# A change to a kernel

A Trainium2 kernel in raw Bass. Each change is traced through the code before it is run; then its result is given, and at the end why.

## The inputs

From the reference program:

~~~python
kernel_name = 'mk_flamingo_gated_d4_seqx_r4_3864b2'
~~~

The reference program's inputs, by name, type and shape:

~~~text
x: float32 [8, 256, 512]
ctx_2048: float32 [8, 256, 512]
g_xattn: float32 [4]
g_ffn: float32 [4]
L0_xattn_w: float32 [512]
L0_xattn_u: float32 [512]
L0_ffn_w_gate_up: float32 [2816, 512]
L0_ffn_w_down: float32 [512, 1408]
L0_ffn_norm_weight: float32 [512]
L1_xattn_Wq: float32 [512, 512]
L1_xattn_Wg: float32 [512, 512]
L1_xattn_bg: float32 [512]
L1_xattn_Wkv: float32 [1024, 512]
L1_xattn_Wo: float32 [512, 512]
L1_ffn_ln_gamma: float32 [512]
L1_ffn_ln_beta: float32 [512]
L1_ffn_spline_bases: float32 [64, 8, 16]
L1_ffn_spline_slopes: float32 [64, 8, 16]
L1_ffn_output_scale: float32 [64]
L2_xattn_time_decay: float32 [512]
L2_xattn_time_first: float32 [512]
L2_ffn_router_w: float32 [8, 512]
L2_ffn_down_w: float32 [8, 16, 512]
L2_ffn_up_w: float32 [8, 512, 16]
L3_xattn_decay: float32 []
L3_xattn_W_in: float32 [512, 512]
L3_xattn_b_in: float32 [512]
L3_xattn_W_out: float32 [512, 512]
L3_xattn_b_out: float32 [512]
L3_xattn_gamma: float32 [512]
L3_xattn_beta: float32 [512]
L3_ffn_Wq: float32 [512, 512]
L3_ffn_keys: float32 [4, 128, 2, 64]
L3_ffn_e_down: float32 [4096, 512]
L3_ffn_e_up: float32 [4096, 512]
~~~

## The kernel

This version passes the check below. Parts that the changes do not touch are left out, as marked.

~~~python
from contextlib import ExitStack
import concourse.bass as bass
from concourse import mybir
ALU = mybir.AluOpType
ACT = mybir.ActivationFunctionType
F32 = mybir.dt.float32
BF16 = mybir.dt.bfloat16
F32R = mybir.dt.float32r
U32 = mybir.dt.uint32
AX = mybir.AxisListType
P = 128
B, T, D = 8, 256, 512
N = B * T
NT = N // P
DC = D // P
TB = T // P
LN_EPS = 1e-5
# ... lines 18 to 21 left out
def here(i, h):
    return 2 * i + h + 3
def before(i, h):
    return 2 * i + h + 1
def both(i):
    return 2 * i + 4
class Phase:
# ... lines 29 to 31 left out
        self.sems, self.before = [], Phase.last
    def sb(self, name, shape, dt=F32):
        return self.ctx.enter_context(self.nc.sbuf_tensor(f"{self.name}_{name}", shape, dt))
    def ps(self, name, shape, dt=F32):
        return self.ctx.enter_context(self.nc.psum_tensor(f"{self.name}_{name}", shape, dt))
    def sem(self, name):
        s = self.held.enter_context(self.nc.semaphore(f"{self.name}_{name}"))
        self.sems.append(s)
        return s
    pair_sem = sem
# ... lines 42 to 48 left out
                def _(sp):
                    for s in self.sems:
                        sp.sem_clear(s)
# ... lines 52 to 59 left out
def count_from_two(eng, *sems):
    for s in sems:
        eng.sem_inc(s, 2)
def row_stats(dve, stats, m, var, w1, w2, step, at):
    dve.tensor_tensor(w1, stats[:, :, 1], stats[:, :, 4], ALU.add).then_inc(step, 1)
    dve.tensor_tensor(w2, stats[:, :, 1], stats[:, :, 4], ALU.subtract).then_inc(step, 1)
    dve.tensor_tensor(var, stats[:, :, 2], stats[:, :, 5], ALU.add).then_inc(step, 1)
    dve.wait_ge(step, at + 3)
    dve.tensor_scalar(m, w1, 0.5, None, ALU.mult).then_inc(step, 1)
    dve.scalar_tensor_tensor(w2, w2, 0.25, w2, ALU.mult, ALU.mult).then_inc(step, 1)
    dve.wait_ge(step, at + 5)
    dve.scalar_tensor_tensor(var, var, 1.0 / D, w2, ALU.mult, ALU.add).then_inc(step, 1)
    return at + 6
def rsqrt(dve, act_ask, act_said, asked, out, a, root, w, step, at):
    dve.wait_ge(step, at)
    dve.sem_inc(act_ask, 1)
    dve.wait_ge(act_said, asked)
    dve.reciprocal(out, root).then_inc(step, 1)
    dve.wait_ge(step, at + 1)
    dve.tensor_tensor(w, out, out, ALU.mult).then_inc(step, 1)
    dve.wait_ge(step, at + 2)
    dve.tensor_tensor(w, w, a, ALU.mult).then_inc(step, 1)
    dve.wait_ge(step, at + 3)
    dve.tensor_scalar(w, w, -0.5, 1.5, ALU.mult, ALU.add).then_inc(step, 1)
    dve.wait_ge(step, at + 4)
    dve.tensor_tensor(out, out, w, ALU.mult).then_inc(step, 1)
    return at + 5
# ... lines 87 to 97 left out
def wkv_phase(nc, R, A, name, gate, w_name, u_name, KV=None, rows_dram=None, raw=None):
    ph = Phase(nc, name)
    first = KV is not None
    X, ident, tg, stats = R["X"], R["ident"], R["tg"], R["stats"]
# ... lines 102 to 105 left out
    m, var, rstd, w1, w2, nm = (ph.sb(n, [P, NT]) for n in ("m", "var", "rstd", "w1", "w2", "nm"))
    root = w2 if first else ph.sb("root", [P, NT])
# ... lines 108 to 116 left out
    wu_in, v_in = ph.sem("wu_in"), [ph.sem(f"v_in{k}") for k in range(3)]
    step, var_ready, lnv_ready, rooted, nm_ready = (ph.sem(n) for n in ("step", "var", "lnv", "rooted", "nm"))
# ... lines 119 to 121 left out
    t_ready, m_ready, y_ready, yT_ready, x_ready = (ph.sem(n) for n in ("t", "mr", "y", "yT", "x"))
    own = not first
    if own:
        rowsum, part = ph.sb("rowsum", [P, NT]), ph.sb("part", [P, 1])
        dev = [ph.sb(f"dev{j}", [P, D], BF16) for j in range(TB)]
        part_made, mean_ready, dev_ready = ph.sem("part"), ph.sem("mean"), ph.sem("dev")
# ... lines 128 to 157 left out
    block = ph.start()
# ... lines 159 to 331 left out
    def _(act):
# ... lines 333 to 386 left out
        def deviate(b):
            act.wait_ge(mean_ready, b + 1)
            for j in range(TB):
# ... lines 390 to 392 left out
                act.activation(dev[j][:, :], X[:, t, :], ACT.Square, scale=-1.0, bias=stats[:, t, 1:2],
                               accum_out=stats[:, t, 2:3]).then_inc(dev_ready, 1)
# ... lines 395 to 494 left out
    def _(pool):
        if first:
# ... lines 497 to 499 left out
            pool.affine_select(out=ident[:, :], in_=ident[:, :], compare_op=ALU.not_equal, fill=1.0, base=0,
                               pattern=[[-1, P]], channel_multiplier=1).then_inc(zeroed, 1)
# ... lines 502 to 507 left out
        if own:
            pool.memset(part[:, :], 1.0 / D).then_inc(part_made, 1)
            pool.wait_ge(part_made, 1)
            for b in range(B if first else B - 1):
                pool.wait_ge(x_ready, TB * (b + 1))
                ts = slice(TB * b, TB * (b + 1))
# ... lines 514 to 516 left out
    def _(dve):
# ... lines 518 to 609 left out
        def add_to_x(b):
            for j in range(TB):
                t = TB * b + j
                dve.wait_ge(yT_ready, t + 1)
                dve.scalar_tensor_tensor(X[:, t, :], y_ps[j][:, :, :].rearrange("p c n -> p (c n)"),
                                         ntg[:, 0:1], X[:, t, :], ALU.mult, ALU.add).then_inc(x_ready, 1)
            for j in range(TB):
                t = TB * b + j
                dve.wait_ge(x_ready, t + 1)
                dve.bn_stats(stats[:, t, :], X[:, t, :])
# ... lines 620 to 682 left out
def ternary_phase(nc, R, A, wgu_q, holes, unit, wgu, wd, sums):
    ph = Phase(nc, "ternary")
    F = A["L0_ffn_w_downT"].shape[0]
    FC = F // P
    tot, scale = ph.sb("tot", [P, 2]), ph.sb("scale", [P, 2])
    s_ps = ph.ps("s_ps", [P, 35])
    added, step = ph.sem("added"), ph.sem("step")
    scaled, clipped, rounded, done, kept = (ph.sem(n) for n in ("scaled", "clipped", "rounded", "done", "kept"))
    block = ph.start()
# ... lines 692 to 697 left out
    def _(pe):
        ph.tidy(pe)
        pe.matmul(s_ps[:, :], lhsT=R["ones"][:, :], rhs=sums[:, :], start=True, stop=True).then_inc(added, 1)
    @block.scalar
    def _(act):
        act.wait_ge(step, 5)
        for w, _, k in parts[own:]:
            act.activation(w, w, ACT.Identity, scale=scale[:, k:k + 1], bias=R["magic"][:, 0:1]).then_inc(scaled, 1)
        for n, (w, q, _) in enumerate(parts[own:]):
            act.wait_ge(clipped, n + 1)
            if n == 2:
                act.wait_ge(done, 1)
            elif n:
                act.wait_ge(kept, 2 if n > 2 else 1)
            act.activation(q, w, ACT.Identity, bias=R["magic"][:, 1:2]).then_inc(done, 1)
# ... lines 713 to 745 left out
def bitnet_phase(nc, R, A, wgu_q, wd_q, unit, hq, Wh, Wl, Wr, bg, gate):
    ph = Phase(nc, "L0f")
    X, identb, tg, stats, magic = R["X"], R["identb"], R["tg"], R["stats"], R["magic"]
    F = wgu_q.shape[3]
# ... lines 750 to 752 left out
    m, var, r1, r2, root, w1, w2 = (ph.sb(n, [P, NT]) for n in ("m", "var", "r1", "r2", "root", "w1", "w2"))
# ... lines 754 to 765 left out
    nw_in, step, asked, rooted = ph.sem("nw_in"), ph.sem("step"), ph.sem("asked"), ph.sem("rooted")
# ... lines 767 to 770 left out
    gu_ready, rl_ready, sq_ready, hid_ready = (ph.pair_sem(n) for n in ("gu", "rl", "sq", "hid"))
    hm_ready, hc_ready, hr_ready, hs_ready, hk_ready, hq_ready = (ph.pair_sem(n) for n in ("hm", "hc", "hr", "hs", "hk", "hq"))
    h_turned, hqT_ready, o_ready, x_ready, st_ready = (ph.pair_sem(n) for n in ("h_turned", "hqT", "o", "x", "st"))
    block = ph.start()
# ... lines 775 to 785 left out
    def _(sp):
        sp.dma_start(nw[:, :], A["L0_ffn_norm_weight"].partition_broadcast(P)).then_inc(nw_in, 16)
        for k, n in enumerate(("L1_xattn_WqT", "L1_xattn_WgT", "L1_xattn_WoT")):
            sp.dma_start(Wr[:, k * DC:(k + 1) * DC, :], A[n].rearrange("(c p) n -> p c n", p=P)).then_inc(W_in, 16)
        sp.dma_start(bg[:, :], A["L1_xattn_bg"].rearrange("(c p) -> p c", p=P), allow_slow_non_contiguous=True).then_inc(W_in, 16)
        sp.wait_ge(W_in, 64)
        sp.wait_ge(Wl_ready, NT + 2)
# ... lines 793 to 889 left out
    def _(pool):
        count_from_two(pool, Wh_ready, Wl_ready, hq_ready)
        with pool.Fori(0, NT // 2) as i:
            for h in range(2):
                n = 2 * i + h
                pool.wait_ge(hk_ready, n + 3)
                pool.wait_ge(h_turned, n + 1)
                pool.tensor_tensor(hq[h][:, :], hid[h][:, :], magic[:, 1:2].to_broadcast([P, F]), ALU.add).then_inc(hq_ready, 1)
                pool.wait_ge(W_in, 64)
                pool.tensor_copy(Whs[:, bass.ds(n, 1), :], Wrs[:, bass.ds(n, 1), :]).then_inc(Wh_ready, 1)
                pool.wait_ge(Wh_ready, n + 3)
                pool.tensor_tensor(Wls[:, bass.ds(n, 1), :], Wrs[:, bass.ds(n, 1), :], Whs[:, bass.ds(n, 1), :].bitcast(F32),
                                   ALU.subtract).then_inc(Wl_ready, 1)
    @block.vector
    def _(dve):
# ... lines 905 to 930 left out
        def scale(n, h):
# ... lines 932 to 996 left out
def linear_attention_phase(nc, R, A, KV, Wh, Wl, bg, gate, room):
    ph = Phase(nc, "L1x")
    X, ident, tg, stats = R["X"], R["ident"], R["tg"], R["stats"]
# ... lines 1000 to 1004 left out
    m, var, rstd, root, w1, w2, nm = (ph.sb(n, [P, NT]) for n in ("m", "var", "rstd", "root", "w1", "w2", "nm"))
    nbg, eps = ph.sb("nbg", [P, DC]), ph.sb("eps", [P, 1])
# ... lines 1007 to 1016 left out
    step, lnv_ready, rooted, nm_ready, var_ready, cleared = (ph.sem(n) for n in ("step", "lnv", "rooted", "nm", "var", "cleared"))
# ... lines 1018 to 1021 left out
    agh_ready, agl_ready, o_ready, x_ready = (ph.sem(n) for n in ("agh", "agl", "o", "x"))
    block = ph.start()
# ... lines 1024 to 1027 left out
    def _(pool):
        for h in range(2):
            pool.memset(kv[h][:, :, :, :, :], 0.0).then_inc(cleared, 1)
        pool.wait_ge(cleared, 2)
        for u in range(NU):
            since(pool, nd_ready, DC * (u - 1))
            for b in range(2):
                g = slice((2 * u + b) * DC, (2 * u + b + 1) * DC)
                for n in range(P // HD):
                    d = slice(n * HD, (n + 1) * HD)
                    pool.tensor_copy(kv[u % 2][d, b, :, 0, d], KV[d, g, 0:HD])
                    last = pool.tensor_copy(kv[u % 2][d, b, :, 1, d], KV[d, g, HD:HD + 1].to_broadcast([HD, DC, HD]))
            last.then_inc(kv_ready, 1)
# ... lines 1041 to 1137 left out
    def _(dve):
# ... lines 1139 to 1165 left out
        def add_to_x(k):
            dve.wait_ge(o_ready, k + 1)
            dve.scalar_tensor_tensor(X[:, k, :], o_ps[k % 2][:, :], tg[:, gate:gate + 1], X[:, k, :], ALU.mult, ALU.add).then_inc(x_ready, 1)
# ... lines 1169 to 1215 left out
def linker(eng, sem, at=0):
    count = [at]
    def link(ins):
        count[0] += 1
        ins.then_inc(sem, 1)
        eng.wait_ge(sem, count[0])
        return count[0]
    return link
def spline_phase(nc, R, A, gate, mean):
    ph = Phase(nc, "L1f")
    X, ident, ones, tg, stats = R["X"], R["ident"], R["ones"], R["tg"], R["stats"]
    NTL, NCL, SL, GR = 64, 8, 8, 16
    NP = NT // 2
# ... lines 1229 to 1232 left out
    m, var, v0, r1, r2, root, w1, w2 = (ph.sb(n, [P, NT]) for n in ("m", "var", "v0", "r1", "r2", "root", "w1", "w2"))
# ... lines 1234 to 1254 left out
    step, chain, asked, rooted = ph.sem("step"), ph.sem("chain"), ph.sem("asked"), ph.sem("rooted")
    nm_ready, own_made, sigs_ready, xn_ready, x_turned, sgT_ready, scored = (
        ph.sem(n) for n in ("nm", "own", "sigs", "xn", "x_turned", "sgT", "scored"))
# ... lines 1258 to 1262 left out
    put_ready, x_ready, st_ready = ph.pair_sem("put"), ph.pair_sem("x"), ph.pair_sem("st")
# ... lines 1264 to 1268 left out
    c_in, w_in, b_in, d_in = [ph.sem(f"c_in{k}") for k in range(2)], ph.sem("w_in"), ph.sem("b_in"), ph.sem("d_in")
    kept, wsel_made, summed, copied, turned, turned_back, mixed, mixed_back, proj = (
        ph.sem(n) for n in ("kept", "wsel", "summed", "copied", "turned", "turned_back", "mixed", "mixed_back", "proj"))
    block = ph.start()
    @block.sync
    def _(sp):
        sp.dma_start(slopes[:, :, :], A["L1_ffn_spline_slopes"].rearrange("a b g -> (a b) g").rearrange("(c p) g -> p c g", p=P)).then_inc(sl_in, 16)
        sp.dma_start(gT[:, :], A["L1_ffn_ln_gamma"].rearrange("(c p) -> p c", p=P), allow_slow_non_contiguous=True).then_inc(row_in, 16)
        sp.dma_start(bT[:, :], A["L1_ffn_ln_beta"].rearrange("(c p) -> p c", p=P), allow_slow_non_contiguous=True).then_inc(row_in, 16)
        sp.dma_start(TAB[:, 0:SL * GR], A["L1_ffn_spline_bases"].rearrange("a b g -> a (b g)")).then_inc(tab_in, 16)
        sp.dma_start(TAB[:, SL * GR:2 * SL * GR], A["L1_ffn_spline_slopes"].rearrange("a b g -> a (b g)")).then_inc(tab_in, 16)
        sp.dma_start(TAB[:, SC:SC + 1], A["L1_ffn_output_scale"].unsqueeze(1)).then_inc(tab_in, 16)
        for k, n in enumerate(("L1_ffn_ln_gamma", "L1_ffn_ln_beta")):
            sp.dma_start(TAB[:, SC + 1 + k * SL:SC + 1 + (k + 1) * SL], A[n].rearrange("(a b) -> a b", b=SL)).then_inc(tab_in, 16)
        sp.dma_start(K[:, 0:1], A["L3_xattn_decay"].partition_broadcast(P)).then_inc(d_in, 16)
        sp.dma_start(bi[:, :], A["L3_xattn_b_in"].rearrange("(c p) -> p c", p=P), allow_slow_non_contiguous=True).then_inc(b_in, 16)
        for k in range(2):
            sp.dma_start(C[:, k * NT // 2:(k + 1) * NT // 2, :],
                         A["ctx"].rearrange("(t p) c -> p t c", p=P)[:, k * NT // 2:(k + 1) * NT // 2, :]).then_inc(c_in[k], 16)
        for w, n in ((Wi, "L3_xattn_W_inT"), (Wo, "L3_xattn_W_outT")):
            sp.dma_start(w[:, :, :], A[n].rearrange("(c p) n -> p c n", p=P)).then_inc(w_in, 16)
    @block.gpsimd
    def _(pool):
# ... lines 1292 to 1297 left out
        pool.affine_select(out=own[:, :, :], in_=own[:, :, :], compare_op=ALU.is_ge, fill=0.0, base=0,
                           pattern=[[P, DC], [-SL, NTL]], channel_multiplier=1).then_inc(own_made, 1)
        pool.wait_ge(own_made, 2)
        pool.affine_select(out=own[:, :, :], in_=own[:, :, :], compare_op=ALU.is_ge, fill=0.0, base=SL - 1,
                           pattern=[[-P, DC], [SL, NTL]], channel_multiplier=-1).then_inc(own_made, 1)
# ... lines 1303 to 1382 left out
    def _(act):
# ... lines 1384 to 1389 left out
        def signs(g, c):
# ... lines 1391 to 1393 left out
            act.activation(sgT[g % 2][:, c, :], t_ps[c % 2][:, :, :].rearrange("p t n -> p (t n)"), ACT.Sign,
                           scale=gT[:, c:c + 1], bias=bT[:, c:c + 1]).then_inc(sgT_ready, 1)
# ... lines 1396 to 1432 left out
    def _(dve):
# ... lines 1434 to 1436 left out
        dve.tensor_scalar(var[:, :], v0[:, :], LN_EPS, None, ALU.add).then_inc(step, 1)
        n = rsqrt(dve, asked, rooted, 1, r1[:, :], var[:, :], root[:, :], w1[:, :], step, n + 1)
        dve.wait_ge(step, n)
        link = linker(dve, chain)
# ... lines 1441 to 1449 left out
        dve.tensor_scalar(shift[:, :], shift[:, :], tg[:, gate:gate + 1], -1.0, ALU.mult, ALU.mult).then_inc(nm_ready, 1)
# ... lines 1451 to 1456 left out
        dve.tensor_tensor(sigs[:, :, :], own[:, :, :], ss[:, 0, :].unsqueeze(2).to_broadcast([P, DC, NTL]), ALU.mult).then_inc(sigs_ready, 1)
        dve.wait_ge(io_made, 3)
        H = NT // 2
        for k in range(2):
# ... lines 1461 to 1470 left out
            dve.tensor_tensor(OH[:, s, :], TS[:, s, :], KM[:, s].unsqueeze(2).to_broadcast([P, H, NTL]), ALU.is_equal).then_inc(oh_made, 1)
            dve.wait_ge(oh_made, k + 1)
            for i in range(k * NP // 2, (k + 1) * NP // 2):
                dve.wait_ge(xs_ready, before(i, 1))
                dve.tensor_tensor(sg[1][:, :].rearrange("p (b a) -> p a b", b=SL), XN[:, 2 * i + 1, :].rearrange("p (a b) -> p a b", b=SL),
                                  OH[:, 2 * i + 1, :].unsqueeze(2).to_broadcast([P, NTL, SL]), ALU.mult).then_inc(xm_dve, 1)
# ... lines 1477 to 1512 left out
        link(dve.tensor_tensor(U[:, :, :], XS[:, :, :], RNG[:, :, 1:2].to_broadcast([P, NT, SL]), ALU.add))
        link(dve.tensor_tensor(U[:, :, :], U[:, :, :], RG[:, :].unsqueeze(2).to_broadcast([P, NT, SL]), ALU.mult))
# ... lines 1515 to 1518 left out
        link(dve.tensor_tensor(GI[:, :, :], GI[:, :, :], Z[:, :, :], ALU.subtract))
        link(dve.tensor_tensor(U[:, :, :], U[:, :, :], GI[:, :, :], ALU.subtract))
        link(dve.tensor_tensor(KN[:, :, :], kio[:, :].unsqueeze(1).to_broadcast([P, NT * SL, GR]),
                               GI[:, :, :].rearrange("p t j -> p (t j)").unsqueeze(2).to_broadcast([P, NT * SL, GR]), ALU.is_equal))
# ... lines 1523 to 1527 left out
        link(dve.tensor_tensor(DL[:, :, :], DL[:, :, :], U[:, :, :], ALU.mult))
        link(dve.tensor_tensor(DL[:, :, :], DL[:, :, :], Z[:, :, :], ALU.add))
        link(dve.tensor_tensor(DL[:, :, :], DL[:, :, :], LUT[:, :, SC:SC + 1].to_broadcast([P, NT, SL]), ALU.mult))
        dve.tensor_scalar(DL[:, :, :], DL[:, :, :], tg[:, gate:gate + 1], None, ALU.mult).then_inc(dl_made, 1)
        dve.wait_ge(moved, NT)
        with dve.Fori(0, NP) as i:
            for h in range(2):
                t = 2 * i + h
                dve.wait_ge(put_ready, here(i, h))
                dve.tensor_tensor(X[:, t, :], X[:, t, :], sg[h][:, :], ALU.add).then_inc(x_ready, 1)
            for h in range(2):
                t = 2 * i + h
# ... lines 1540 to 1553 stand in the diff
    def two(n, shape):
        return [ph.sb(f"{n}{h}", shape) for h in range(2)]
    xn, xT, a, aT = two("xn", [P, D]), two("xT", [P, DC, P]), two("a", [P, EI]), two("aT", [P, P])
    t_ps = [ph.ps(f"t_ps{h}", [P, DC, P]) for h in range(2)]
    h_ps = [ph.ps(f"h_ps{h}", [P, EI + E]) for h in range(2)]
    a_ps = [ph.ps(f"a_ps{h}", [P, P]) for h in range(2)]
    o_ps = [ph.ps(f"o_ps{h}", [P, D]) for h in range(2)]
    w_in, step, chain, asked, rooted, iota_made = (ph.sem(n) for n in ("w_in", "step", "chain", "asked", "rooted", "iota"))
# ... lines 1562 to 1581 stand in the diff
                pe.wait_ge(xT_ready, before(i, h))
                for c in range(DC):
                    last = pe.transpose(t_ps[h][:, c, :], xn[h][:, c * P:(c + 1) * P], ident[:, :])
                last.then_inc(turned, 1)
        def down(i):
            for h in range(2):
                pe.wait_ge(xT_ready, here(i, h))
                pe.wait_ge(H_ready, before(i, h))
                pe.wait_ge(LG_ready, before(i, h))
                for c in range(DC):
                    last = pe.matmul(h_ps[h][:, :], lhsT=xT[h][:, c, :], rhs=W[:, c, :], start=(c == 0), stop=(c == DC - 1))
                last.then_inc(h_ready, 1)
        def turn_a(i):
            for h in range(2):
                pe.wait_ge(a_ready, here(i, h))
                pe.wait_ge(aT_ready, before(i, h))
                pe.transpose(a_ps[h][:, :], a[h][:, :], ident[:, :]).then_inc(a_turned, 1)
        def up_again(i):
            for h in range(2):
                pe.wait_ge(aT_ready, here(i, h))
# ... lines 1602 to 1607 stand in the diff
        down(NP - 1)
        turn_a(0)
        with pe.Fori(0, NP - 1) as i:
            up_again(i)
            turn_a(i + 1)
        up_again(NP - 1)
    @block.scalar
    def _(act):
        count_from_two(act, xT_ready, H_ready, LG_ready, aT_ready)
        act.wait_ge(asked, 1)
        act.activation(root[:, :], var[:, :], ACT.Sqrt).then_inc(rooted, 1)
        act.activation(w3[:, :], tg[:, 0:1], ACT.Silu)
        def copy_turned(i, h):
            act.wait_ge(turned, here(i, h))
            act.wait_ge(h_ready, before(i, h))
            act.activation(xT[h][:, :, :], t_ps[h][:, :, :], ACT.Copy).then_inc(xT_ready, 1)
        def keep_hidden(i, h):
            act.wait_ge(h_ready, here(i, h))
            act.activation(H[:, 2 * i + h, :], h_ps[h][:, 0:EI], ACT.Silu).then_inc(H_ready, 1)
            act.activation(LG[:, 2 * i + h, :], h_ps[h][:, EI:EI + E], ACT.Copy).then_inc(LG_ready, 1)
        for h in range(2):
            copy_turned(0, h)
        with act.Fori(0, NP - 1) as i:
# ... lines 1631 to 1637 left out
        with act.Fori(0, NP) as i:
            for h in range(2):
                act.wait_ge(a_turned, here(i, h))
                act.wait_ge(o_ready, before(i, h))
                act.activation(aT[h][:, :], a_ps[h][:, :], ACT.Copy).then_inc(aT_ready, 1)
    @block.vector
    def _(dve):
        count_from_two(dve, xn_ready, a_ready, x_ready, st_ready)
        n = row_stats(dve, stats, m[:, :], var[:, :], w1[:, :], w2[:, :], step, 0)
        dve.wait_ge(step, n)
        dve.tensor_scalar(var[:, :], var[:, :], LN_EPS, None, ALU.add).then_inc(step, 1)
        n = rsqrt(dve, asked, rooted, 1, rstd[:, :], var[:, :], root[:, :], w1[:, :], step, n + 1)
        dve.wait_ge(step, n)
        with dve.Fori(0, NP) as i:
            for h in range(2):
                t = 2 * i + h
# ... lines 1654 to 1661 stand in the diff
        link(dve.tensor_reduce(MX[:, :], LG[:, :, :], AX.X, ALU.add))
        link(dve.reciprocal(MX[:, :], MX[:, :]))
        link(dve.tensor_tensor(WT[:, :, :], LG[:, :, :], MX[:, :].unsqueeze(2).to_broadcast([P, NT, E]), ALU.mult))
        link(dve.tensor_copy(RM[:, :, :], WT[:, :, :]))
        dve.wait_ge(iota_made, 1)
        for k in range(2):
            link(dve.tensor_reduce(MX[:, :], RM[:, :, :], AX.X, ALU.max))
            link(dve.tensor_tensor(K1[:, :, :], RM[:, :, :], MX[:, :].unsqueeze(2).to_broadcast([P, NT, E]), ALU.is_equal))
            link(dve.tensor_tensor(K1[:, :, :], K1[:, :, :], FI[:, :].unsqueeze(1).to_broadcast([P, NT, E]), ALU.mult))
            link(dve.tensor_reduce(MX[:, :], K1[:, :, :], AX.X, ALU.max))
            link(dve.tensor_tensor(K1[:, :, :], K1[:, :, :], MX[:, :].unsqueeze(2).to_broadcast([P, NT, E]), ALU.is_equal))
            if k == 0:
# ... lines 1674 to 1679 left out
        def weigh(i):
            for h in range(2):
                t = 2 * i + h
                dve.wait_ge(a_turned, before(i, h))
                dve.tensor_tensor(a[h][:, :].rearrange("p (e k) -> p e k", k=I),
                                  H[:, bass.ds(t, 1), :].rearrange("p t (e k) -> p (t e) k", k=I),
                                  WT[:, bass.ds(t, 1), :].rearrange("p a b -> p (a b)").unsqueeze(2).to_broadcast([P, E, I]),
                                  ALU.mult).then_inc(a_ready, 1)
        def add_to_x(i):
            for h in range(2):
                t = 2 * i + h
                dve.wait_ge(o_ready, here(i, h))
                dve.scalar_tensor_tensor(X[:, t, :], o_ps[h][:, :], tg[:, gate:gate + 1], X[:, t, :], ALU.mult, ALU.add).then_inc(x_ready, 1)
            for h in range(2):
                t = 2 * i + h
                dve.wait_ge(x_ready, here(i, h))
                dve.bn_stats(stats[:, t, :], X[:, t, :]).then_inc(st_ready, 1)
        weigh(0)
        with dve.Fori(0, NP - 1) as i:
            weigh(i + 1)
# ... lines 1700 to 1810 stand in the diff
    X, ident, stats = R["X"], R["ident"], R["stats"]
    NP = NT // 2
    HD, NK, KB = 4, 128, 8
    S = HD * KB
    E1 = A["L3_ffn_e_down"].shape[0]
    NQ, TG = 3, NT - NG
    tg = R["tg"]
    xT = ph.sb("xT", [P, DC, N])
    m, var, rstd, root, w1, w2 = (ph.sb(n, [P, NT]) for n in ("m", "var", "rstd", "root", "w1", "w2"))
    nm = ph.sb("nm", [P, NT])
    def two(n, shape, dt=F32):
        return [ph.sb(f"{n}{h}", shape, dt) for h in range(2)]
# ... lines 1823 to 1825 left out
    I, FW, PK = ph.sb("I", [P, 2, 2, S]), ph.sb("FW", [P, NT, S]), ph.sb("PK", [P, NT, S])
# ... lines 1827 to 1831 left out
    t_ps = [ph.ps(f"t_ps{h}", [P, DC, P]) for h in range(2)]
    q_ps = [ph.ps(f"q_ps{h}", [P, HD, P]) for h in range(2)]
    s_ps = [ph.ps(f"s_ps{h}", [P, 2 * HD, NK]) for h in range(2)]
    nm_ready, zeroed, io_made = ph.sem("nm"), ph.sem("zeroed"), ph.sem("io")
    step, chain, asked, rooted, xT_out, found, masked, keys_kept = ph.sem("step"), ph.sem("chain"), ph.sem("asked"), ph.sem("rooted"), ph.sem("xT_out"), ph.sem("found"), ph.sem("masked"), ph.sem("keys_kept")
    xn_ready, turned, xT_ready, q_ready, qT_ready, s_ready, sims_ready = (ph.pair_sem(n) for n in ("xn", "turned", "xT", "q", "qT", "s", "sims"))
    best_ready, at_ready, sums_ready, fin_ready, pk_ready, kept = (ph.pair_sem(n) for n in ("best", "at", "sums", "fin", "pk", "kept"))
    block = ph.start()
    @block.sync
    def _(sp):
        for q in range(NQ):
            sp.wait_ge(xT_ready, 4 * q + 6)
            sp.dma_start(xT_dram[q], xT[:, :, q * 4 * P:(q + 1) * 4 * P]).then_inc(xT_out, 16)
        sp.wait_ge(xT_out, 16 * NQ)
    @block.gpsimd
    def _(pool):
        for k, v in enumerate((-(KB - 1) / 2, KB * MAGIC, -KB * MAGIC)):
            pool.memset(near[:, k:k + 1], v).then_inc(zeroed, 1)
        pool.wait_ge(zeroed, 3)
        pool.iota(kio[:, 0, :], pattern=[[KB, KB]], base=0, channel_multiplier=0, allow_small_or_imprecise_dtypes=True).then_inc(io_made, 1)
        pool.iota(kio[:, 1, :], pattern=[[1, KB]], base=0, channel_multiplier=0, allow_small_or_imprecise_dtypes=True).then_inc(io_made, 1)
        with pool.Fori(0, NP) as i:
            pool.wait_ge(kept, both(i))
            for k in range(3):
                pool.tensor_tensor(rank[:, 0, :, :], rank[:, 0 if k else 1, :, :],
                                   near[:, k:k + 1].unsqueeze(2).to_broadcast([P, 2, S]), ALU.add).then_inc(found, 1)
                pool.wait_ge(found, FS * i + k + 1)
            pool.tensor_tensor(rank[:, 1, :, :], rank[:, 1, :, :], rank[:, 0, :, :], ALU.subtract).then_inc(found, 1)
            for j in range(2):
                pool.wait_ge(masked, 2 * i + 1 + j)
                M4 = M2[:, j, :, :].rearrange("p (a s) k -> p a s k", s=KB)
                pool.tensor_tensor(M4, M4, I[:, j, :, :].rearrange("p t (n k) -> p (t n) k", k=KB).unsqueeze(2).to_broadcast([P, 2 * HD, KB, KB]),
                                   ALU.mult).then_inc(found, 1)
    @block.tensor
    def _(pe):
        count_from_two(pe, turned, q_ready, s_ready)
        ph.tidy(pe)
        def pair(i, *regroup):
            for h in range(2):
                pe.wait_ge(xn_ready, here(i, h))
                pe.wait_ge(xT_ready, before(i, h))
# ... lines 1873 to 1875 left out
            for h in range(2):
                pe.wait_ge(xT_ready, here(i, h))
                pe.wait_ge(qT_ready, before(i, h))
# ... lines 1879 to 1885 left out
            for h in range(2):
                pe.wait_ge(qT_ready, here(i, h))
                pe.wait_ge(sims_ready, before(i, h))
# ... lines 1889 to 1896 left out
    def _(act):
        count_from_two(act, xn_ready, xT_ready, qT_ready, sims_ready)
        act.wait_ge(asked, 1)
        act.activation(root[:, :], var[:, :], ACT.Sqrt).then_inc(rooted, 1)
        def normalise(t, h):
            act.activation(xn[h][:, :], X[:, t, :], ACT.Identity, bias=nm[:, bass.ds(t, 1)], scale=rstd[:, bass.ds(t, 1)]).then_inc(xn_ready, 1)
        def pair(i, more):
            for h in range(2):
                t = 2 * i + h
                act.wait_ge(turned, here(i, h))
                act.activation(xT[:, :, bass.ds(t * P, P)], t_ps[h][:, :, :], ACT.Copy).then_inc(xT_ready, 1)
# ... lines 1908 to 1910 left out
            for h in range(2):
                act.wait_ge(q_ready, here(i, h))
                act.wait_ge(s_ready, before(i, h))
# ... lines 1914 to 1989 left out
        link = linker(dve, chain)
# ... lines 1991 to 2005 left out
def retrieve_phase(nc, R, A, name, xT_dram, rows_dram, first, second, idx, wts, stat, gate, out):
    ph = Phase(nc, name)
    X, tg = R["X"], R["tg"]
    NQ, CH = 3, 512
    TG, S, SG, LAG, ND = NT - NG, 32, 8, 12, 5
# ... lines 2011 to 2013 left out
    NP = EB // 2
    GR = CH // 4 // EB
# ... lines 2016 to 2043 left out
    summed, y_ready, stored = ph.sem("summed"), ph.sem("y"), ph.sem("stored")
# ... lines 2045 to 2051 left out
    block = ph.start()
    @block.sync
    def _(sp):
        def load_down(n, h):
            sp.wait_ge(edl_ready, n + 1)
            sp.dma_start(ed[h][:, :, :], A["L3_ffn_e_down"][bass.ds(n % EB, 1)].rearrange("e p c k -> p (e c) k")).then_inc(ed_in[h], 16)
        def load_up(n, h):
            sp.wait_ge(eul_ready, n + 1)
            sp.dma_start(eu[h][:, :], A["L3_ffn_e_up"][bass.ds(n % EB, 1)].rearrange("e p c -> p (e c)")).then_inc(eu_in[h], 16)
        load_up(0, 0)
        load_down(0, 0)
        load_down(1, 1)
        load_up(1, 1)
        with sp.Fori(1, NQ * NP) as i:
            load_down(2 * i, 0)
            load_down(2 * i + 1, 1)
            load_up(2 * i, 0)
            load_up(2 * i + 1, 1)
# ... lines 2070 to 2162 left out
    def _(act):
# ... lines 2164 to 2185 left out
        def one_hot(n, h):
# ... lines 2187 to 2191 left out
            for g in range(GR):
                last = act.activation(oh1[h][:, g, :], oh1[h][:, g, :], ACT.Relu, scale=minus[:, n * GR + g:n * GR + g + 1],
                                      bias=first[:, 1, n * GR + g:n * GR + g + 1])
# ... lines 2195 to 2243 left out
    def _(dve):
# ... lines 2245 to 2263 left out
        def split_x(q):
            for c in range(DC):
                dve.wait_ge(xh_ready, DC * q + c + 1)
                dve.tensor_tensor(xl[:, c, :], xc[:, c, :], xh[:, c, :].bitcast(F32), ALU.subtract).then_inc(xl_ready, 1)
        def down_low(n, h):
            dve.wait_ge(edh_ready, n + 3)
            dve.tensor_tensor(edl[h][:, :, :], ed[h][:, :, :], edh[h][:, :, :].bitcast(F32), ALU.subtract).then_inc(edl_ready, 1)
        def up_low(n, h):
            dve.wait_ge(euh_ready, n + 3)
            dve.tensor_tensor(eul[h][:, :], eu[h][:, :], euh[h][:, :].bitcast(F32), ALU.subtract).then_inc(eul_ready, 1)
        def dot(j):
# ... lines 2275 to 2277 left out
            dve.scalar_tensor_tensor(gd[j % ND][:, :], gd[j % ND][:, :], 1.0, xs[:, j // S, :], ALU.mult, ALU.mult,
                                     accum_out=hid[:, j:j + 1]).then_inc(dotted, 1)
# ... lines 2280 to 2323 left out
        for t in range(NG):
            dve.tensor_scalar(xs[:, t, :], X[:, TG + t, :], stat[:, 0, t:t + 1], stat[:, 1, t:t + 1],
                              ALU.subtract, ALU.mult).then_inc(xs_ready, 1)
# ... lines 2327 to 2330 left out
        for q in range(NQ):
# ... lines 2332 to 2337 left out
            for a in range(tiles[q]):
                dve.scalar_tensor_tensor(X[:, 4 * q + a, :], o_ps[a][:, :], tg[:, gate:gate + 1], X[:, 4 * q + a, :],
                                         ALU.mult, ALU.add).then_inc(y_ready, 1)
    ph.end()
def build(nc, A, out):
    with ExitStack() as ctx:
        def sb(name, shape, dt=F32):
            return ctx.enter_context(nc.sbuf_tensor(name, shape, dt))
        R = {"ident": sb("ident", [P, P]), "identb": sb("identb", [P, P], BF16), "ones": sb("ones", [P, P]),
             "tg": sb("tg", [P, 8]), "stats": sb("stats", [P, NT, 6]), "magic": sb("magic", [P, 2])}
        F = A["L0_ffn_w_downT"].shape[0]
        rows = nc.dram_tensor("rows", (4096, D), F32, kind="Internal").ap()
        xT = nc.dram_tensor("xT", (3, P, DC, D), F32, kind="Internal").ap()
        with nc.sbuf_tensor("X", [P, NT, D], F32) as X:
            R["X"] = X
            with nc.sbuf_tensor("KV", [P, B * DC, 33], F32) as KV, nc.sbuf_tensor("wgu", [P, DC, 2 * F], F32) as wgu, \
                    nc.sbuf_tensor("sums", [P, 35], F32) as sums, nc.sbuf_tensor("unit", [P, 3], F32) as unit:
# ... lines 2355 to 2357 left out
                with nc.sbuf_tensor("wd", [P, F // P, D], F32) as wd:
                    wkv_phase(nc, R, A, "L0x", 0, "L0_xattn_w", "L0_xattn_u", KV, raw=(wgu, wd, sums))
                    ternary_phase(nc, R, A, wgu_q, holes, unit, wgu, wd, sums)
                with nc.sbuf_tensor("Wh", [P, 3 * DC, D], F32R) as Wh, nc.sbuf_tensor("Wl", [P, 3 * DC, D], F32R) as Wl, \
                        nc.sbuf_tensor("bg", [P, DC], F32) as bg:
                    with nc.sbuf_tensor("Wr", [P, 3 * DC, D], F32) as Wr:
                        bitnet_phase(nc, R, A, wgu_q, wd_q, unit, holes[:, 4:6, :], Wh, Wl, Wr, bg, 4)
                    linear_attention_phase(nc, R, A, KV, Wh, Wl, bg, 1, wgu[:, :, :].rearrange("p c n -> p (c n)"))
            late = ExitStack()
            mean, first, second = (late.enter_context(nc.sbuf_tensor(n, s, d)) for n, s, d in (
                ("mean", [B, D], F32), ("first", [P, 2, NT * 32], F32), ("second", [P, NT * 32], BF16)))
            idx, wts, stat = (late.enter_context(nc.sbuf_tensor(n, s, d)) for n, s, d in (
# ... lines 2370 to 2378 stand in the diff
def kernel(**inputs):
    import numpy as np
    import concourse.bacc as bacc
    from concourse.bass_utils import run_bass_kernel_spmd
    def rows(name, n):
        return np.ascontiguousarray(inputs[name]).reshape(n, -1)
    def turned(name, n):
        return np.ascontiguousarray(rows(name, n).T)
    laid = {
        "x": rows("x", N),
        "ctxT": turned("ctx_2048", N),
# ... lines 2390 to 2402 left out
        **{n: inputs[n] for n in ("L3_xattn_b_in", "L3_xattn_b_out", "L3_xattn_gamma", "L3_xattn_beta")},
        "L3_ffn_Wq": inputs["L3_ffn_Wq"],
# ... lines 2405 to 2410 left out
    arrays, A = {}, {}
# ... lines 2412 to 2414 left out
        A[name] = nc.dram_tensor(f"in_{name}", a.shape, mybir.dt.from_np(a.dtype), kind="ExternalInput").ap()
# ... lines 2416 to 2419 left out
~~~

## The check

Each version is built for the chip and then run in the instruction-level simulator with its race detector on. The run must end, and the outputs must be finite and agree with the reference within bounds. A version can fail by a data race, a semaphore race, a deadlock, NaN or inf, wrong values, a read of memory that it has not written, or a refusal by the build. The simulator fills memory that was never written with NaN and refuses most reads of bytes that still belong to an earlier tile. The race detector takes semaphore waits and drains, with what follows from them, as order. Queue order serves between TensorE's matmuls and transposes, except in the row-tile case below; on another engine it does not order a compute instruction's write after an earlier compute instruction's read, whatever the distance. It also counts as data races, when nothing orders them, two engines on one PSUM bank and 32-partition quadrant, reads included; two matmuls from different row tiles of one tiling mode into one bank and quadrant; and two Pool instructions in which different Q7 cores both read or both write the same 16 partitions, the cores being counted from each operand's start partition. A wait on an engine's compute instruction covers its earlier compute instructions. Most reads of SBUF or PSUM bytes last written under another tensor's name are refused, padding included.

## Change 1, to the kernel above

~~~diff
--- before.py
+++ after.py
@@ -1540,14 +1540,14 @@
                 dve.wait_ge(x_ready, here(i, h))
                 dve.bn_stats(stats[:, t, :], X[:, t, :]).then_inc(st_ready, 1)
     ph.end()
-def experts_phase(nc, R, A, gate):
+def experts_phase(nc, R, A, gate, late_gate, mean, Wq, Kd, gamma, beta, pr, sel):
     ph = Phase(nc, "L2f")
     X, ident, tg, stats = R["X"], R["ident"], R["tg"], R["stats"]
     E, I = 8, 16
     EI = E * I
     NP = NT // 2
     m, var, rstd, root, w1, w2 = (ph.sb(n, [P, NT]) for n in ("m", "var", "rstd", "root", "w1", "w2"))
-    w3 = ph.sb("w3", [P, 1])
+    w3, bo, bmean = ph.sb("w3", [P, 1]), ph.sb("bo", [B, D]), ph.sb("bmean", [B, 2])
     W, up = ph.sb("W", [P, DC, EI + E]), ph.sb("up", [P, D])
     H, LG = ph.sb("H", [P, NT, EI]), ph.sb("LG", [P, NT, E])
     MX, WT, FI, K1, MK, RM = ph.sb("MX", [P, NT]), ph.sb("WT", [P, NT, E]), ph.sb("FI", [P, E]), ph.sb("K1", [P, NT, E]), ph.sb("MK", [P, NT, E]), ph.sb("RM", [P, NT, E])
@@ -1562,20 +1562,34 @@
     xn_ready, turned, xT_ready, h_ready, H_ready, LG_ready = (ph.pair_sem(n) for n in ("xn", "turned", "xT", "h", "H", "LG"))
     ex_asked, ex_ready = ph.sem("ex_asked"), ph.sem("ex")
     a_ready, a_turned, aT_ready, o_ready, x_ready, st_ready = (ph.pair_sem(n) for n in ("a", "a_turned", "aT", "o", "x", "st"))
+    v_in, Kd_zero, route_in, sel_made = (ph.sem(n) for n in ("v_in", "Kd_zero", "route_in", "sel_made"))
     block = ph.start()
     @block.sync
     def _(sp):
         sp.dma_start(W[:, :, 0:EI], A["L2_ffn_downT"].rearrange("(c p) n -> p c n", p=P)).then_inc(w_in, 16)
         sp.dma_start(W[:, :, EI:EI + E], A["L2_ffn_routerT"].rearrange("(c p) n -> p c n", p=P)).then_inc(w_in, 16)
         sp.dma_start(up[:, :], A["L2_ffn_up"]).then_inc(w_in, 16)
+        sp.dma_start(bo[:, :], A["L3_xattn_b_out"].partition_broadcast(B)).then_inc(v_in, 16)
+        sp.dma_start(gamma[:, :], A["L3_xattn_gamma"].partition_broadcast(P)).then_inc(v_in, 16)
+        sp.dma_start(beta[:, :], A["L3_xattn_beta"].partition_broadcast(P)).then_inc(v_in, 16)
+        sp.dma_start(Wq[:, :, :], A["L3_ffn_Wq"].rearrange("(c p) n -> p c n", p=P)).then_inc(route_in, 16)
+        sp.wait_ge(Kd_zero, 1)
+        for j in range(2):
+            sp.dma_start(Kd[j * 64:(j + 1) * 64, :, j * P:(j + 1) * P],
+                         A["L3_ffn_keys"][j].rearrange("d h k -> d h k")).then_inc(route_in, 16)
+        sp.wait_ge(route_in, 48)
     @block.gpsimd
     def _(pool):
         pool.iota(FI[:, :], pattern=[[-1, E]], base=E, channel_multiplier=0, allow_small_or_imprecise_dtypes=True).then_inc(iota_made, 1)
+        pool.memset(Kd[:, :, :], 0.0).then_inc(Kd_zero, 1)
+        pool.memset(sel[:, :, :], 0.0).then_inc(sel_made, 1)
+        pool.wait_ge(sel_made, 1)
+        pool.affine_select(out=sel[:, :, :], in_=sel[:, :, :], compare_op=ALU.not_equal, fill=1.0, base=0,
+                           pattern=[[-1, B], [0, P]], channel_multiplier=1).then_inc(sel_made, 1)
     @block.tensor
     def _(pe):
         count_from_two(pe, turned, h_ready, a_turned, o_ready)
         ph.tidy(pe)
-        pe.wait_ge(w_in, 48)
         def turn(i):
             for h in range(2):
                 pe.wait_ge(xn_ready, here(i, h))
@@ -1602,6 +1616,7 @@
                 pe.wait_ge(x_ready, before(i, h))
                 pe.matmul(o_ps[h][:, :], lhsT=aT[h][:, :], rhs=up[:, :], start=True, stop=True).then_inc(o_ready, 1)
         turn(0)
+        pe.wait_ge(w_in, 48)
         with pe.Fori(0, NP - 1) as i:
             turn(i + 1)
             down(i)
@@ -1654,8 +1669,14 @@
                 dve.wait_ge(turned, before(i, h))
                 dve.tensor_scalar(xn[h][:, :], X[:, t, :], m[:, bass.ds(t, 1)], rstd[:, bass.ds(t, 1)],
                                   ALU.subtract, ALU.mult).then_inc(xn_ready, 1)
+        link = linker(dve, chain)
+        dve.wait_ge(v_in, 48)
+        link(dve.scalar_tensor_tensor(pr[:, :], mean[:, :], 1.0, bo[:, :], ALU.mult, ALU.add, accum_out=bmean[:, 0:1]))
+        link(dve.tensor_scalar(bmean[:, 1:2], bmean[:, 0:1], 1.0 / D, None, ALU.mult))
+        link(dve.tensor_scalar(pr[:, :], pr[:, :], bmean[:, 1:2], None, ALU.subtract))
+        link(dve.tensor_scalar(gamma[:, :], gamma[:, :], tg[:, late_gate:late_gate + 1], None, ALU.mult))
+        link(dve.tensor_scalar(beta[:, :], beta[:, :], tg[:, late_gate:late_gate + 1], None, ALU.mult))
         dve.wait_ge(LG_ready, 2 * NP + 2)
-        link = linker(dve, chain)
         link(dve.tensor_reduce(MX[:, :], LG[:, :, :], AX.X, ALU.max))
         dve.tensor_tensor(LG[:, :, :], LG[:, :, :], MX[:, :].unsqueeze(2).to_broadcast([P, NT, E]), ALU.subtract).then_inc(ex_asked, 1)
         dve.wait_ge(ex_ready, 1)
@@ -1700,111 +1721,115 @@
             add_to_x(i)
         add_to_x(NP - 1)
     ph.end()
-def decay_phase(nc, R, A, gate, mean, Wq, Kd):
+def decay_phase(nc, R, gamma, beta, pr, sel):
     ph = Phase(nc, "L3x")
-    X, tg, stats = R["X"], R["tg"], R["stats"]
-    NP = NT // 2
-    m, var, rstd, root, w1, w2 = (ph.sb(n, [P, NT]) for n in ("m", "var", "rstd", "root", "w1", "w2"))
+    X, stats = R["X"], R["stats"]
+    HT = NT // 2
+    m, var, rstd, root, w1, w2, mid, nmid, sq, rowsum = (
+        ph.sb(n, [P, NT]) for n in ("m", "var", "rstd", "root", "w1", "w2", "mid", "nmid", "sq", "rowsum"))
+    eps = ph.sb("eps", [P, 1])
     Y = ph.sb("Y", [P, NT, D])
-    st2 = ph.sb("st2", [P, NT, 6])
-    sel = ph.sb("sel", [B, B, P])
-    gamma, beta, bo = ph.sb("gamma", [P, D]), ph.sb("beta", [P, D]), ph.sb("bo", [B, D])
-    pr, SB = ph.sb("pr", [B, D]), ph.sb("SB", [P, B, D])
     z = [ph.sb(f"z{h}", [P, D]) for h in range(2)]
-    b_ps = [ph.ps(f"b_ps{h}", [P, D]) for h in range(2)]
-    bo_in, v_in, proj_back = ph.sem("bo_in"), ph.sem("v_in"), ph.sem("proj_back")
-    step, asked, rooted, sel_made = (ph.sem(n) for n in ("step", "asked", "rooted", "sel"))
-    spread, SB_ready = ph.pair_sem("spread"), ph.pair_sem("SB")
-    y_ready, y_stat, z_ready, xb_ready, x_ready = (ph.pair_sem(n) for n in ("y", "y_stat", "z", "xb", "x"))
-    row_made = ph.sem("row_made")
-    Kd_zero, route_in = ph.sem("Kd_zero"), ph.sem("route_in")
+    dev = [ph.sb(f"dev{h}", [P, D], BF16) for h in range(2)]
+    b_ps = [ph.ps(f"b_ps{b}", [P, D]) for b in range(B)]
+    step, asked, rooted, eps_made, spread = (ph.sem(n) for n in ("step", "asked", "rooted", "eps_made", "spread"))
+    mid_ready, y_ready, sq_ready, root_ready, z_ready, xb_ready, x_ready, mean_ready, st_ready = (
+        ph.sem(n) for n in ("mid", "y", "sq", "root", "z", "xb", "x", "mean", "st"))
     block = ph.start()
-    @block.sync
-    def _(sp):
-        sp.dma_start(bo[:, :], A["L3_xattn_b_out"].partition_broadcast(B)).then_inc(bo_in, 16)
-        sp.dma_start(gamma[:, :], A["L3_xattn_gamma"].partition_broadcast(P)).then_inc(v_in, 16)
-        sp.dma_start(beta[:, :], A["L3_xattn_beta"].partition_broadcast(P)).then_inc(v_in, 16)
-        sp.dma_start(Wq[:, :, :], A["L3_ffn_Wq"].rearrange("(c p) n -> p c n", p=P)).then_inc(route_in, 16)
-        sp.wait_ge(Kd_zero, 1)
-        for j in range(2):
-            sp.dma_start(Kd[j * 64:(j + 1) * 64, :, j * P:(j + 1) * P],
-                         A["L3_ffn_keys"][j].rearrange("d h k -> d h k")).then_inc(route_in, 16)
-        sp.wait_ge(route_in, 48)
     @block.gpsimd
     def _(pool):
-        count_from_two(pool, xb_ready)
-        pool.memset(Kd[:, :, :], 0.0).then_inc(Kd_zero, 1)
-        pool.memset(sel[:, :, :], 0.0).then_inc(sel_made, 1)
-        pool.wait_ge(sel_made, 1)
-        pool.affine_select(out=sel[:, :, :], in_=sel[:, :, :], compare_op=ALU.not_equal, fill=1.0, base=0,
-                           pattern=[[-1, B], [0, P]], channel_multiplier=1).then_inc(sel_made, 1)
-        pool.wait_ge(row_made, 2)
-        with pool.Fori(0, NP) as i:
-            for h in range(2):
-                pool.wait_ge(y_ready, here(i, h))
-                pool.tensor_tensor(X[:, 2 * i + h, :], X[:, 2 * i + h, :], beta[:, :], ALU.add).then_inc(xb_ready, 1)
+        pool.memset(eps[:, :], LN_EPS).then_inc(eps_made, 1)
+        for t in range(NT):
+            pool.wait_ge(y_ready, t + 1)
+            pool.tensor_tensor(X[:, t, :], X[:, t, :], beta[:, :], ALU.add).then_inc(xb_ready, 1)
     @block.tensor
     def _(pe):
-        count_from_two(pe, spread)
+        for b in range(B):
+            pe.matmul(b_ps[b][:, :], lhsT=sel[:, b, :], rhs=pr[:, :], start=True, stop=True).then_inc(spread, 1)
         ph.tidy(pe)
-        pe.wait_ge(proj_back, 1)
-        pe.wait_ge(sel_made, 2)
-        for b in range(B):
-            pe.wait_ge(SB_ready, before(b // 2, b % 2))
-            pe.matmul(b_ps[b % 2][:, :], lhsT=sel[:, b, :], rhs=pr[:, :], start=True, stop=True).then_inc(spread, 1)
     @block.scalar
     def _(act):
-        count_from_two(act, SB_ready)
-        for n in range(2):
-            act.wait_ge(asked, n + 1)
-            act.activation(root[:, :], var[:, :], ACT.Sqrt).then_inc(rooted, 1)
-            if n == 0:
-                for b in range(B):
-                    act.wait_ge(spread, here(b // 2, b % 2))
-                    act.activation(SB[:, b, :], b_ps[b % 2][:, :], ACT.Copy).then_inc(SB_ready, 1)
+        act.wait_ge(asked, 1)
+        act.activation(root[:, :], var[:, :], ACT.Sqrt).then_inc(rooted, 1)
+        act.wait_ge(mid_ready, 2)
+        for g in range(2):
+            for t in range(HT * g, HT * (g + 1)):
+                act.wait_ge(y_ready, t + 1)
+                if t >= 2:
+                    act.wait_ge(sq_ready, t - 1)
+                act.activation(dev[t % 2][:, :], Y[:, t, :], ACT.Square, bias=nmid[:, t:t + 1],
+                               accum_out=sq[:, t:t + 1]).then_inc(sq_ready, 1)
+            if g == 0:
+                act.wait_ge(eps_made, 1)
+            ts = slice(HT * g, HT * (g + 1))
+            act.wait_ge(sq_ready, HT * (g + 1))
+            act.activation(root[:, ts], sq[:, ts], ACT.Sqrt, scale=1.0 / D, bias=eps[:, 0:1]).then_inc(root_ready, 1)
+        for t in range(NT - 1):
+            act.wait_ge(x_ready, t + 1)
+            act.activation(stats[:, t, 1:5:3], rowsum[:, t:t + 1].to_broadcast([P, 2]), ACT.Copy, scale=1.0 / D).then_inc(mean_ready, 1)
+            act.wait_ge(mean_ready, t + 1)
+            if t < 2:
+                act.wait_ge(sq_ready, NT)
+            else:
+                act.wait_ge(st_ready, t - 1)
+            act.activation(dev[t % 2][:, :], X[:, t, :], ACT.Square, scale=-1.0, bias=stats[:, t, 1:2],
+                           accum_out=stats[:, t, 2:3]).then_inc(st_ready, 1)
     @block.vector
     def _(dve):
-        count_from_two(dve, y_ready, y_stat, z_ready, x_ready)
-        dve.wait_ge(bo_in, 16)
-        dve.tensor_tensor(pr[:, :], mean[:, :], bo[:, :], ALU.add).then_inc(proj_back, 1)
         n = row_stats(dve, stats, m[:, :], var[:, :], w1[:, :], w2[:, :], step, 0)
+        dve.memset(stats[:, 0:NT - 1, 5:6], 0.0)
         dve.wait_ge(step, n)
         dve.tensor_scalar(var[:, :], var[:, :], LN_EPS, None, ALU.add).then_inc(step, 1)
         n = rsqrt(dve, asked, rooted, 1, rstd[:, :], var[:, :], root[:, :], w1[:, :], step, n + 1)
         dve.wait_ge(step, n)
-        dve.wait_ge(v_in, 32)
-        dve.tensor_scalar(gamma[:, :], gamma[:, :], tg[:, gate:gate + 1], None, ALU.mult).then_inc(row_made, 1)
-        dve.tensor_scalar(beta[:, :], beta[:, :], tg[:, gate:gate + 1], None, ALU.mult).then_inc(row_made, 1)
-        with dve.Fori(0, NP) as i:
+        dve.tensor_tensor(mid[:, :], m[:, :], rstd[:, :], ALU.mult).then_inc(mid_ready, 1)
+        dve.scalar_tensor_tensor(nmid[:, :], m[:, :], -1.0, rstd[:, :], ALU.mult, ALU.mult).then_inc(mid_ready, 1)
+        def make_y(t):
+            if t % TB == 0:
+                dve.wait_ge(spread, t // TB + 1)
+            dve.scalar_tensor_tensor(Y[:, t, :], X[:, t, :], rstd[:, t:t + 1], b_ps[t // TB][:, :], ALU.mult, ALU.add).then_inc(y_ready, 1)
+        def scale_y(g, n):
+            ts = slice(HT * g, HT * (g + 1))
+            dve.wait_ge(sq_ready, HT * (g + 1))
+            dve.tensor_scalar(var[:, ts], sq[:, ts], 1.0 / D, LN_EPS, ALU.mult, ALU.add).then_inc(step, 1)
+            dve.wait_ge(root_ready, g + 1)
+            dve.reciprocal(w2[:, ts], root[:, ts]).then_inc(step, 1)
+            dve.wait_ge(step, n + 2)
+            dve.tensor_tensor(w1[:, ts], w2[:, ts], w2[:, ts], ALU.mult).then_inc(step, 1)
+            dve.wait_ge(step, n + 3)
+            dve.tensor_tensor(w1[:, ts], w1[:, ts], var[:, ts], ALU.mult).then_inc(step, 1)
+            dve.wait_ge(step, n + 4)
+            dve.tensor_scalar(w1[:, ts], w1[:, ts], -0.5, 1.5, ALU.mult, ALU.add).then_inc(step, 1)
+            dve.wait_ge(step, n + 5)
+            dve.tensor_tensor(w2[:, ts], w2[:, ts], w1[:, ts], ALU.mult).then_inc(step, 1)
+            dve.wait_ge(step, n + 6)
+            return n + 6
+        def add_to_x(i):
             for h in range(2):
                 t = 2 * i + h
-                dve.wait_ge(SB_ready, i + 3)
-                dve.scalar_tensor_tensor(Y[:, t, :], X[:, t, :], rstd[:, bass.ds(t, 1)], SB[:, i, :], ALU.mult, ALU.add).then_inc(y_ready, 1)
+                if i:
+                    dve.wait_ge(x_ready, t - 1)
+                dve.scalar_tensor_tensor(z[h][:, :], Y[:, t, :], mid[:, t:t + 1], gamma[:, :], ALU.subtract, ALU.mult).then_inc(z_ready, 1)
             for h in range(2):
                 t = 2 * i + h
-                dve.wait_ge(y_ready, here(i, h))
-                dve.bn_stats(st2[:, t, :], Y[:, t, :]).then_inc(y_stat, 1)
-        dve.wait_ge(y_stat, 2 * NP + 2)
-        n = row_stats(dve, st2, m[:, :], var[:, :], w1[:, :], w2[:, :], step, n)
-        dve.wait_ge(step, n)
-        dve.tensor_scalar(var[:, :], var[:, :], LN_EPS, None, ALU.add).then_inc(step, 1)
-        n = rsqrt(dve, asked, rooted, 2, rstd[:, :], var[:, :], root[:, :], w1[:, :], step, n + 1)
-        dve.wait_ge(step, n)
-        dve.wait_ge(row_made, 2)
-        with dve.Fori(0, NP) as i:
-            for h in range(2):
-                t = 2 * i + h
-                dve.wait_ge(x_ready, before(i, h))
-                dve.scalar_tensor_tensor(z[h][:, :], Y[:, t, :], m[:, bass.ds(t, 1)], gamma[:, :], ALU.subtract, ALU.mult).then_inc(z_ready, 1)
-            for h in range(2):
-                t = 2 * i + h
-                dve.wait_ge(z_ready, here(i, h))
-                dve.wait_ge(xb_ready, here(i, h))
-                dve.scalar_tensor_tensor(X[:, t, :], z[h][:, :], rstd[:, bass.ds(t, 1)], X[:, t, :], ALU.mult, ALU.add).then_inc(x_ready, 1)
-            for h in range(2):
-                t = 2 * i + h
-                dve.wait_ge(x_ready, here(i, h))
-                dve.bn_stats(stats[:, t, :], X[:, t, :])
+                dve.wait_ge(z_ready, t + 1)
+                dve.wait_ge(xb_ready, t + 1)
+                if t < NT - 1:
+                    dve.scalar_tensor_tensor(X[:, t, :], z[h][:, :], w2[:, t:t + 1], X[:, t, :], ALU.mult, ALU.add,
+                                             accum_out=rowsum[:, t:t + 1]).then_inc(x_ready, 1)
+                else:
+                    dve.scalar_tensor_tensor(X[:, t, :], z[h][:, :], w2[:, t:t + 1], X[:, t, :], ALU.mult, ALU.add).then_inc(x_ready, 1)
+        dve.wait_ge(mid_ready, 2)
+        for t in range(NT):
+            make_y(t)
+        n = scale_y(0, n + 0)
+        for i in range(HT // 2):
+            add_to_x(i)
+        n = scale_y(1, n)
+        for i in range(HT // 2, HT):
+            add_to_x(i)
+        dve.wait_ge(x_ready, NT)
+        dve.bn_stats(stats[:, NT - 1, :], X[:, NT - 1, :])
     ph.end()
 def route_phase(nc, R, A, name, xT_dram, first, second, idx, wts, stat, gate, Wq, Kd):
     ph = Phase(nc, name)
@@ -2370,9 +2395,11 @@
                 ("idx", [P, NG * 32], U32), ("wts", [P, NG * 32], F32), ("stat", [P, 2, NG], F32)))
             spline_phase(nc, R, A, 5, mean)
             wkv_phase(nc, R, A, "L2x", 2, "L2_xattn_time_decay", "L2_xattn_time_first", rows_dram=rows)
-            experts_phase(nc, R, A, 6)
             with nc.sbuf_tensor("Wq", [P, DC, D], F32) as Wq, nc.sbuf_tensor("Kd", [P, 4, 2 * P], F32) as Kd:
-                decay_phase(nc, R, A, 3, mean, Wq, Kd)
+                with nc.sbuf_tensor("gamma", [P, D], F32) as gamma, nc.sbuf_tensor("beta", [P, D], F32) as beta, \
+                        nc.sbuf_tensor("pr", [B, D], F32) as pr, nc.sbuf_tensor("sel", [B, B, P], F32) as sel:
+                    experts_phase(nc, R, A, 6, 3, mean, Wq, Kd, gamma, beta, pr, sel)
+                    decay_phase(nc, R, gamma, beta, pr, sel)
                 route_phase(nc, R, A, "L3r", xT, first, second, idx, wts, stat, 7, Wq, Kd)
             retrieve_phase(nc, R, A, "L3f", xT, rows, first, second, idx, wts, stat, 7, out)
             late.close()
~~~

### Trace

1. Hunks in order.
 - `experts_phase` takes `late_gate, mean, Wq, Kd, gamma, beta, pr, sel`. It adds `bo` [8,512] and `bmean` [8,2].
 - It adds semaphores `v_in`, `Kd_zero`, `route_in`, `sel_made`, three row DMAs, the `Wq` load and two `Kd` loads. Pool gains memsets of `Kd` and `sel` and one `affine_select`.
 - `pe.wait_ge(w_in, 48)` moves below `turn(0)`.
 - DVE creates `link` earlier and makes centred `pr` and gated `gamma`, `beta`.
 - `decay_phase` is rewritten: eight PSUM tiles `b_ps`, a ScalarE Square for the variance, unrolled loops, and `stats` partly written by ScalarE.
 - `build` widens the scope of `Wq`, `Kd` and opens four tensors around both phases.

2. Experts, DMAs and Pool. `v_in` gets three increments of 16 and the only wait is for the full 48, so no partial count can release it. `route_in` gets `Wq` and two `Kd` loads, and `sp.wait_ge(route_in, 48)` is again the total. The Trainium skill warns that DMAs sharing a semaphore make intermediate values meaningless; here only totals are used. The `Kd` loads follow `sp.wait_ge(Kd_zero, 1)`, so the memset is complete. `sel` is filled, then `pool.wait_ge(sel_made, 1)`, then selected in place. All start at partition 0.

3. Is the moved `w_in` wait late for any reader? `turn(0)` transposes `xn` with `ident`. `W` is first read in `down(i)` inside the Fori and `up` in `up_again`; both stand after the wait.

4. Experts DVE. `link` increments `chain` and waits after every instruction, so `pr` (sum, `bmean[:, 0:1]`), then `bmean[:, 1:2]`, then the subtraction are ordered. `mean` comes from the spline phase and `bo`, `gamma`, `beta` after `v_in` 48. The accumulated result of `scalar_tensor_tensor` with op1 add: the passing `dot` uses mult, mult with `accum_out` as a sum, so the accumulation is a sum and not op1. Could the early wait deadlock? SP issues the `v_in` loads before its only earlier-blocking wait on Pool, and neither depends on DVE. The linker starts once at 0 and keeps counting; the lines 1674 to 1679 are left out, but the later printed uses are the same closure.

5. Space. In experts the growth is `Wq` 8 KiB, `Kd` 4, `gamma`, `beta`, `pr`, `bo` 2 each, `sel` 4: about 24 KiB beside `X` 32 KiB, `H` 8 and other tiles of a few KiB. Decay drops `SB` 16 KiB. No limit is near. PSUM in decay: eight [P,512] fp32 tiles of 2 KiB take exactly eight banks, and nothing else in the phase takes PSUM.

6. Decay PE. The matmuls come before `ph.tidy(pe)` and have lost the `proj_back` and `sel_made` waits. Who orders `sel`, `pr` and the banks? They are products of the preceding phase. The crossing itself stands in left-out lines, but `row_stats` in the same and other phases reads `stats` at its start with no wait, so phases are separated. Each matmul has K=8, N=512, one bank, `start=True`. DVE waits for `spread` at t//2+1 before reading bank t//2, while PE writes later banks; no bank is shared in time. `make_y` has one PSUM input, which VectorE allows.

7. Decay counts on `step`. `row_stats` returns 6; the `var` add gives 7; `rsqrt(..., n + 1)` starts at 7 and returns 12. `scale_y(0, 12)`: `var` 13, reciprocal 14, wait 14; product 15, wait 15; 16, wait 16; 17, wait 17; 18, wait 18. `scale_y(1, 18)` ends at 24. Each read follows its wait, and `root[:, ts]` follows `root_ready` 1 or 2. ScalarE rewriting `root` follows `mid_ready` 2, after DVE's reciprocal.

8. Does the unawaited `dve.memset(stats[:, 0:NT - 1, 5:6], 0.0)` overtake reads of `stats`? Queue order would not serve. The three reading instructions are the first three in `row_stats`, and `dve.wait_ge(step, at + 3)` stands there before the memset is issued. That wait covers them.

9. ScalarE, first pass. t=0 waits `y_ready` 1; t=1 waits 2; t=2 also waits `sq_ready` 1, the end of tile 0, so `dev[0]` may be rewritten. t=8 waits `sq_ready` 7 (tile 6); t=15 waits 14 (tile 13). `nmid` follows `mid_ready` 2. At the group end `sq_ready` is 8 or 16 before the `sq` read, and `eps_made` is awaited once. DVE reads columns 0 to 7 while ScalarE writes 8 to 15: disjoint bytes.

10. Pool and `X`. Tile t is rewritten after `y_ready` t+1, which DVE raises when its read of `X[:, t, :]` is complete. DVE touches it again after `xb_ready` t+1. Could a same-engine read of `Y` in `add_to_x` be unordered? For tiles 0 to 7, `sq_ready` 8 follows ScalarE's waits on `y_ready`; for 8 to 15, `sq_ready` 16 does.

11. `add_to_x` trips, NT=16, HT=8. The calls take i=0..3 (t 0..7), then `range(HT // 2, HT)` i=4..7 (t 8..15). i=1, t=2 waits `x_ready` 1, so `z[0]` of tile 0 has been consumed; t=3 waits 2. i=4, t=8 waits 7; i=7, t=15 waits 14. `z_ready` and `xb_ready` reach t+1. `x_ready` ends at 16, which the last `bn_stats` awaits.

12. ScalarE, second pass, t=0..14. After `x_ready` t+1 it writes `stats[:, t, 1:5:3]`, columns 1 and 4, with `rowsum`/D, and waits `mean_ready` t+1 before using the bias. `dev` is guarded by `sq_ready` 16 for t<2, else by `st_ready` t-1 (tile t-2). Tile 15 has no `rowsum` and is not read; `bn_stats` fills it. Columns 5, 1, 4, 2 of a tile have distinct bytes.

13. Values. `pr` rows have mean zero, so the row mean of `Y = X*rstd + b` is `m*rstd`, which is `mid`. `Square(Y + nmid)` summed, over D plus epsilon, is the wanted variance; one Newton step follows, as before. The output is `(Y-mid)*gamma*w2 + X + beta`, with the gate in both rows. For the next phase: m is 0.5 times twice the mean; the difference is 0; the variance is column 2 plus 0, over D. That matches the `row_stats` formula.

14. Deadlock in decay: after the `asked`/`rooted` exchange with ScalarE, DVE finishes all `make_y` on PE alone; ScalarE's first pass needs `mid_ready`, `y_ready` and Pool's `eps_made`, then DVE proceeds through `sq_ready`, `root_ready` and Pool's `xb_ready`. No cycle appears. Every plain semaphore counts from zero, consistent with dropping `count_from_two`. `dev` in bf16 with an fp32 `accum_out` has the form already used in `deviate`.

15. No fault was found. The riskiest accesses are the memset of `stats` column 5, closed by `dve.wait_ge(step, at + 3)`, and ScalarE's rewriting of `stats`, closed by `act.wait_ge(x_ready, t + 1)`. The residual doubt lies in the left-out phase crossing. The forecast is that the version should pass.

Verdict before the run: it passes the check (chance of passing: 88 in 100).

### Result

The version failed with a data race.

~~~text
RaceCondition: Single-core race (core 0)
READ(sel) without proper synchronization with prior op WRITE(sel) which is Pool instruction #171, but this READ is only synchronized with Pool instructions through #170.
Prior Instruction I-7049 :  PL TensorScalarAffineSelect out=[dt.float32@sel_set:[[1024, 8], [1, 1024]]] in=[R[Pool_val_1065353216_7050], dt.float32@sel_set:[[1024, 8], [1, 1024]]] base=0 pattern=[[-1, 8], [0, 128]] channel_multiplier=1 compare_op=AluOpType.not_equal fill_value=nan  update:S[L2f_sel_made]++1
Current Instruction I-7618 :  PE Matmult out=[dt.float32@L3x_b_ps0_set:[[512, 128], [1, 512]]] in=[dt.float32@pr_set:[[512, 8], [1, 512]], dt.float32@sel_set:[[1024, 8], [1, 128]]] start_tensor_calc=True stop_tensor_calc=True tile_size=(32, 128) tile_position=(0, 0)  update:S[L3x_spread]++1
~~~

## Trying a fix

The message pairs Pool instruction #171, the `affine_select` that writes `sel` and raises `L2f_sel_made`, with the first decay matmul into `L3x_b_ps0`. That read is ordered only through #170, which fits the memset before it: Pool awaits `sel_made` 1, but nobody awaits 2. The old decay phase had `pe.wait_ge(sel_made, 2)`; the change moved the production to `experts_phase` and dropped that wait, and step 6 of the trace trusted the crossing. The crossing evidently does not cover Pool's last unawaited instruction. PE is the reader, so PE should await 2 in experts. In decay, ScalarE's last Square raises `st_ready` to 15, while the highest wait is 13, and the next `row_stats` likely reads `stats` unwaited. DVE should await `NT - 1`.

~~~diff
--- before.py
+++ after.py
@@ -1618,4 +1618,5 @@
         turn(0)
         pe.wait_ge(w_in, 48)
+        pe.wait_ge(sel_made, 2)
         with pe.Fori(0, NP - 1) as i:
             turn(i + 1)
@@ -1831,4 +1832,5 @@
         dve.wait_ge(x_ready, NT)
         dve.bn_stats(stats[:, NT - 1, :], X[:, NT - 1, :])
+        dve.wait_ge(st_ready, NT - 1)
     ph.end()
 def route_phase(nc, R, A, name, xT_dram, first, second, idx, wts, stat, gate, Wq, Kd):
~~~

`sel_made` reaches exactly 2 from Pool, which depends on no PE work, so the wait ends and PE's later matmuls follow the selection. `st_ready` reaches exactly 15; its last Square needs `x_ready` 15, raised before the new DVE wait, so no cycle arises. No space is added. The remaining risk is another access that relied on the left-out crossing, such as the matmuls placed before `ph.tidy(pe)`, or wrong values that the race hid. Chance of passing: 84 in 100.

The patched version passed the check.

The run confirms that the patched version passes; it was not run on a chip. `pe.wait_ge(sel_made, 2)` cures the fault. It gives up a little freedom: PE cannot start `down(0)` before the select has landed, where a wait after `up_again(NP - 1)` would serve too. The `st_ready` wait rests on a guess at left-out lines of the crossing and the next phase.

## Why change 1 failed

What decides the case is whether a wait covers Pool's last write, not whether the write stands in an earlier phase: the crossing carries to another engine what Pool has waited for, and not the completion of Pool's last instruction. Before the change, PE itself awaited the completed select in `decay_phase`, ahead of its matmuls.

The lines of the crossing are left out, so what it carries is read from the message, which finds the matmul ordered through #170 and not through #171. The Trainium skill's GPSIMD page agrees: completion gates whatever waits on the instruction's semaphore, and does not hold back the next Pool instruction. On a chip the order is equally missing; a matmul reading stale `sel` would give wrong rows, though the long experts phase makes that improbable.

The trace in hindsight. Step 6 went wrong. It asked who orders `sel` and closed with "phases are separated" because `row_stats` reads `stats` without a wait. That precedent does not show anything for Pool's unawaited write: the DVE writes `stats` last in `experts_phase`, and the DVE itself reads it in `decay_phase`.

Step 2 had the needed count: "then `pool.wait_ge(sel_made, 1)`, then selected in place". By contrast SP ends with `sp.wait_ge(route_in, 48)`, the loads of `gamma` and `beta` are awaited by `dve.wait_ge(v_in, 48)`, and each DVE write to `pr`, `gamma` and `beta` passes through `link`, which waits. Listing the last write of every buffer handed on, with its wait, would have shown none printed for `sel`, which another engine reads next.

The same list at the end of `decay_phase` would have raised a question about ScalarE's last write to `stats`, which step 12 followed only within the phase. The patched version adds a wait there.

Step 15 named other accesses as the riskiest, and within the phase both are ordered by the lines it quoted.

To carry over. When a producer moves into an earlier phase and its consumer's semaphore wait is deleted, find for each handed-over buffer the wait that covers its last write; a phase boundary, like issue order, need not imply that an unawaited instruction has completed.
